# A change to a kernel

A Trainium2 kernel in Tile for eight cores. Each change is traced through the code before it is run; then its result is given, and at the end why.

## The inputs

The reference program's inputs, by name, type and shape, before any split over the cores:

~~~text
x: bfloat16 [32, 512, 512]
adj: bfloat16 [32, 512, 512]
L0_gnn_Wq: bfloat16 [512, 512]
L0_gnn_bq: bfloat16 [512]
L0_gnn_Wk: bfloat16 [512, 512]
L0_gnn_bk: bfloat16 [512]
L0_gnn_Wv: bfloat16 [512, 512]
L0_gnn_bv: bfloat16 [512]
L0_gnn_Wo: bfloat16 [512, 512]
L0_gnn_bo: bfloat16 [512]
L0_gnn_gamma: bfloat16 [512]
L0_gnn_beta: bfloat16 [512]
L1_gnn_fc_w: bfloat16 [512, 512]
L1_gnn_fc_b: bfloat16 [512]
L1_gnn_q_w: bfloat16 [1, 512]
L1_gnn_q_b: bfloat16 [1]
L1_gnn_k_w: bfloat16 [1, 512]
L1_gnn_k_b: bfloat16 [1]
~~~

## The kernel

This version passes the check below.

~~~python
import concourse.bass as bass
import concourse.tile as tile
from concourse import mybir
from concourse.libnrt import PhysicalAddress, get_dma_mask_from_physical
from concourse.masks import make_identity
from concourse.replica_groups import logical_to_physical_core_id
F32 = mybir.dt.float32
BF = mybir.dt.bfloat16
AF = mybir.ActivationFunctionType
ALU = mybir.AluOpType
PSUM = bass.MemoryType.PSUM
NB, N, D, H, DK = 4, 512, 512, 8, 64
LN_EPS, ADJ_MIN, NEG, SLOPE = 1e-5, 1e-8, 1e9, 0.01
CORE = ("core_a", "core_b", "hbm")
def input_shard_spec():
    return {"x": (CORE, None, None), "adj": (CORE, None, None)}
def kernel(tc, ins, outs):
    nc = tc.nc
    out = outs[0]
    recv = [nc.dram_tensor(f"recv{i}", [8, 128, D], BF) for i in range(4 * NB)]
    with (
        tc.sbuf_pool(name="const", bufs=1) as cp,
        tc.sbuf_pool(name="io", bufs=3) as iop,
        tc.sbuf_pool(name="l0", bufs=2) as l0,
        tc.sbuf_pool(name="l1", bufs=2) as l1,
        tc.sbuf_pool(name="hp", bufs=1) as hpool,
        tc.sbuf_pool(name="ep", bufs=2) as ep,
        tc.sbuf_pool(name="mm", bufs=2) as mmp,
        tc.sbuf_pool(name="small", bufs=2) as sp,
        tc.tile_pool(name="psqk", bufs=2, space=PSUM) as psqk,
        tc.tile_pool(name="pspv", bufs=1, space=PSUM) as pspv,
        tc.tile_pool(name="psm", bufs=3, space=PSUM) as psm,
        tc.collective(replica_groups=[list(range(8))], shared_outs=[r[:, :, :] for r in recv], sems=4 * NB) as cc,
    ):
        nc.scalar.preload_act_table_set("natural_log_exp_and_others")
        pid = nc.sync.partition_id()
        warm = cp.tile([128, 512], BF, name="warm")
        nc.vector.memset(warm[:], 0.0)
        wps = psqk.tile([128, 2, 512], F32, name="qk")
        for _ in range(12):
            nc.tensor.matmul(wps[:, 0, :], warm[:, 0:128], warm[:], start=True, stop=True)
        ident = cp.tile([128, 128], BF, name="ident")
        make_identity(nc, ident[:])
        def load_x(b):
            xs = iop.tile([128, 4, D], BF, name="xs")
            nc.sync.dma_start(out=xs[:], in_=ins["x"][b].rearrange("(t p) d -> p t d", p=128))
            return xs
        def load_a(b):
            aj = iop.tile([128, 4, N], BF, name="aj")
            nc.sync.dma_start(out=aj[:], in_=ins["adj"][b].rearrange("(t p) d -> p t d", p=128))
            return aj
        def load_w(name, tag):
            w = l1.tile([128, 4, D], BF, name=tag)
            nc.sync.dma_start(out=w[:], in_=ins[name][:, :].rearrange("(t p) d -> p t d", p=128))
            return w
        def col_bias(src, name):
            t = cp.tile([128, 4], BF, name="cb_" + name)
            nc.sync.dma_start(out=t[:], in_=src.rearrange("(t p) -> p t", p=128))
            return t
        def row_bc(src, name):
            t = cp.tile([128, src.shape[0]], BF, name="rb_" + name)
            nc.sync.dma_start(out=t[:], in_=src.unsqueeze(0).broadcast_to([128, src.shape[0]]))
            return t
        def tr_chunk(pool, src, dst, j2, post=None):
            ps = pool.tile([128, 2, 512], BF, name="ps")
            for jj in range(2):
                for i in range(4):
                    j = 2 * j2 + jj
                    nc.tensor.transpose(ps[:, jj, i * 128:(i + 1) * 128], src[:, i, j * 128:(j + 1) * 128], ident[:])
            o = dst[:, 2 * j2:2 * j2 + 2, :]
            if post is None:
                nc.vector.tensor_copy(o, ps[:])
            else:
                post(o, ps[:], 2 * j2)
        def mm4(ps, lhs, rhs):
            for c in range(4):
                nc.tensor.matmul(ps, lhs(c), rhs(c), start=c == 0, stop=c == 3)
        wT = {}
        C = {}
        B = [dict() for _ in range(NB)]
        def prep_w(pool, key, w, post=None):
            t = cp.tile([128, 4, D], BF, name="T_" + key)
            wT[key] = t
            for j2 in range(2):
                tr_chunk(pool, w, t, j2, post)
                yield
        def proj(b, pool):
            s = B[b]
            s["xT"] = l0.tile([128, 4, N], BF, name="xT")
            for j2 in range(2):
                tr_chunk(pool, s["xs"], s["xT"], j2)
                yield
            s["qT"] = l0.tile([128, 4, N], BF, name="qT")
            s["kT"] = l0.tile([128, 4, N], BF, name="kT")
            s["V"] = V = l0.tile([128, 4, H, DK + 1], BF, name="V")
            nc.gpsimd.memset(V[:, :, :, DK:DK + 1], 1.0)
            s["ajT"] = l0.tile([128, 4, N], BF, name="ajT")
            def qk(o):
                for (w, dst, bias) in (("q", s["qT"], C["bq8"]), ("k", s["kT"], C["bkf"])):
                    ps = pool.tile([128, 512], F32, name="ps")
                    mm4(ps[:], lambda c: wT[w][:, c, o * 128:(o + 1) * 128], lambda c: s["xT"][:, c, :])
                    nc.scalar.activation(dst[:, o, :], ps[:], AF.Identity, bias=bias[:, o:o + 1])
                    yield
            yield from qk(0)
            for j2 in range(2):
                tr_chunk(pool, s["aj"], s["ajT"], j2, post=lambda o, i, j: nc.vector.tensor_scalar_max(o, i, ADJ_MIN))
                yield
            for t in range(4):
                ps = pool.tile([128, 512], F32, name="ps")
                mm4(ps[:], lambda c: s["xT"][:, c, t * 128:(t + 1) * 128], lambda c: wT["v"][:, c, :])
                nc.scalar.copy(V[:, t, :, 0:DK], ps[:].rearrange("p (h d) -> p h d", h=H))
                yield
            for o in range(1, 4):
                yield from qk(o)
        def attention(b):
            s = B[b]
            s["OT"] = OT = l0.tile([128, 4, N], BF, name="OT")
            s["r"] = rall = sp.tile([128, H, 4], F32, name="rall")
            def pvs(hp, E):
                O = l0.tile([128, 4, 128], BF, name="O")
                for e in range(2):
                    h = 2 * hp + e
                    pv = pspv.tile([128, 4, DK + 1], F32, name="pv")
                    for qt in range(4):
                        for kt in range(4):
                            nc.tensor.matmul(pv[:, qt, :], E[:, kt, e, qt * 128:(qt + 1) * 128], s["V"][:, kt, h, :], start=kt == 0, stop=kt == 3)
                        if qt == 1:
                            yield
                    nc.vector.reciprocal(rall[:, h, :], pv[:, :, DK])
                    nc.vector.tensor_tensor(O[:, :, e * DK:(e + 1) * DK], pv[:, :, 0:DK],
                                            rall[:, h, :].unsqueeze(2).broadcast_to([128, 4, DK]), ALU.mult)
                    yield
                ps = psm.tile([128, 512], BF, name="ps")
                for t in range(4):
                    nc.tensor.transpose(ps[:, t * 128:(t + 1) * 128], O[:, t, :], ident[:])
                nc.vector.tensor_copy(OT[:, hp, :], ps[:])
                yield
            prev = iter(())
            for hp in range(4):
                E = ep.tile([128, 4, 2, N], BF, name="E")
                for kt in range(4):
                    ps = psqk.tile([128, 2, 512], F32, name="qk")
                    for e in range(2):
                        r = slice(64 * e, 64 * e + 64)
                        nc.tensor.matmul(ps[:, e, :], s["kT"][r, hp, kt * 128:(kt + 1) * 128], s["qT"][r, hp, :], start=True, stop=True)
                    nc.scalar.activation(E[:, kt], ps[:], AF.Exp)
                    nc.vector.tensor_tensor(E[:, kt], E[:, kt], s["ajT"][:, kt, :].unsqueeze(1).broadcast_to([128, 2, N]), ALU.mult)
                    next(prev, None)
                    yield
                old, prev = prev, pvs(hp, E)
                for _ in old:
                    pass
            for _ in prev:
                yield
        def route(src, dst):
            a, d = logical_to_physical_core_id(src), logical_to_physical_core_id(dst)
            return get_dma_mask_from_physical(a, d), d
        def send(dst, src, sem):
            for arm in tc.SwitchCoreId([mybir.EngineType.Pool], n=128):
                rank, base = arm.logical % 8, arm.logical - arm.logical % 8
                mask, d = route(arm.logical, base)
                pa = PhysicalAddress.from_phys(d, node_id=arm.node_id_4)
                cc.remote_dma(dst[rank, :, :], src, remote_sem=sem, pid=pa.pnc, routing_id=pa.rid, dma_engine_mask=mask)
                if rank == 0:
                    inc = sum(bin(route(base + r, base)[0]).count("1") for r in range(8))
                    cc.wait_inc(sem, inc, acquire=[dst[:, :, :]])
        def post_a(b, pool):
            s = B[b]
            OT = s["OT"]
            pl = pool.tile([128, 4, 4], F32, name="ps")
            for t in range(4):
                for c in range(8):
                    src = OT if c < 4 else s["xT"]
                    nc.tensor.matmul(pl[:, t, :], src[:, c % 4, t * 128:(t + 1) * 128], C["wv"][:, c, :], start=c == 0, stop=c == 7)
            qk1 = sp.tile([128, 4, 2], F32, name="qk1")
            nc.vector.tensor_tensor(qk1[:], pl[:, :, 0:2], C["hc"][:].unsqueeze(1).broadcast_to([128, 4, 2]), ALU.add)
            nc.vector.tensor_tensor(qk1[:], pl[:, :, 2:4], qk1[:], ALU.add)
            yield
            hh = hpool.tile([128, 4, D], F32, name="hh")
            st = sp.tile([128, 4, 6], F32, name="st")
            mv = sp.tile([128, 4, 2], F32, name="mv")
            for t in range(4):
                xe = mmp.tile([128, D], F32, name="xe")
                nc.gpsimd.tensor_tensor(xe[:], s["xs"][:, t, :], C["boe"][:], ALU.add)
                ps = pool.tile([128, 512], F32, name="ps")
                mm4(ps[:], lambda c: OT[:, c, t * 128:(t + 1) * 128], lambda c: wT["o"][:, c, :])
                nc.vector.tensor_tensor(hh[:, t, :], ps[:], xe[:], ALU.add)
                nc.vector.bn_stats(st[:, t, :], hh[:, t, :])
                nc.vector.bn_aggr(mv[:, t, :], st[:, t, :])
                yield
            rstd = sp.tile([128, 4], F32, name="rstd")
            nc.vector.tensor_scalar_add(rstd[:], mv[:, :, 1], LN_EPS)
            nc.scalar.activation(rstd[:], rstd[:], AF.Ln)
            nc.scalar.activation(rstd[:], rstd[:], AF.Exp, scale=-0.5)
            nmr = sp.tile([128, 4], F32, name="nmr")
            nc.vector.tensor_tensor(qk1[:], qk1[:], rstd[:].unsqueeze(2).broadcast_to([128, 4, 2]), ALU.mult)
            nc.vector.tensor_tensor(qk1[:], qk1[:], C["cst"][:].unsqueeze(1).broadcast_to([128, 4, 2]), ALU.add)
            kh = sp.tile([128, 2, 4], BF, name="kh")
            nc.vector.tensor_copy(kh[:, 0, :], qk1[:, :, 1])
            nc.vector.tensor_tensor(kh[:, 1, :], qk1[:, :, 1], kh[:, 0, :], ALU.subtract)
            nc.vector.scalar_tensor_tensor(nmr[:], mv[:, :, 0], -1.0, rstd[:], ALU.mult, ALU.mult)
            yield
            kb = pool.tile([128, 512], F32, name="ps")
            for t in range(4):
                for i in range(2):
                    nc.tensor.matmul(kb[:, t * 128:(t + 1) * 128], kh[:, i, t:t + 1].broadcast_to([128, 128]), ident[:], start=i == 0, stop=i == 1)
            kbs = hpool.tile([128, N], F32, name="kbs")
            nc.scalar.copy(kbs[:], kb[:])
            s["z"] = z = l1.tile([128, 4, D], BF, name="z")
            s["rs"] = rs = l1.tile([128, 4, D], BF, name="rs")
            s["A"] = A = l1.tile([128, 4, N], BF, name="A")
            mx = sp.tile([128, 4], F32, name="mx")
            nm = sp.tile([128, 4], F32, name="nm")
            ss = sp.tile([128, 4], F32, name="ss")
            s["rr"] = rr = sp.tile([128, 4], F32, name="rr")
            yield
            for t in range(4):
                tm = mmp.tile([128, N], F32, name="tm")
                nc.gpsimd.tensor_scalar(tm[:], s["aj"][:, t, :], -1.0, NEG, ALU.add, ALU.mult)
                kq = mmp.tile([128, N], F32, name="kq")
                nc.scalar.activation(kq[:], kbs[:], AF.Identity, bias=qk1[:, t, 0:1])
                m = mmp.tile([128, N], F32, name="m")
                nc.vector.tensor_tensor_reduce(m[:], kq[:], tm[:], 1.0, -3.0e38, ALU.add, ALU.max, mx[:, t:t + 1])
                nc.vector.scalar_tensor_tensor(nm[:, t:t + 1], mx[:, t:t + 1], SLOPE, mx[:, t:t + 1], ALU.mult, ALU.max)
                nc.vector.tensor_scalar_mul(nm[:, t:t + 1], nm[:, t:t + 1], -1.0)
                nc.vector.scalar_tensor_tensor(m[:], m[:], SLOPE, m[:], ALU.mult, ALU.max)
                nc.scalar.activation(A[:, t, :], m[:], AF.Exp, bias=nm[:, t:t + 1], accum_out=ss[:, t:t + 1])
                nc.scalar.activation(z[:, t, :], hh[:, t, :], AF.Identity, bias=nmr[:, t:t + 1], scale=rstd[:, t:t + 1])
                nc.gpsimd.tensor_tensor(rs[:, t, :], z[:, t, :], C["gam"][:], ALU.mult)
                nc.gpsimd.tensor_tensor(rs[:, t, :], rs[:, t, :], C["c0"][:], ALU.add)
                nc.vector.reciprocal(rr[:, t:t + 1], ss[:, t:t + 1])
                yield
        def post_b(b, pool):
            s = B[b]
            z, rs, A, rr = s["z"], s["rs"], s["A"], s["rr"]
            AT, GT = {}, {}
            def tr(t):
                ps = pool.tile([128, 4, 128], BF, name="ps")
                for c in range(4):
                    nc.tensor.transpose(ps[:, c, :], A[:, t, c * 128:(c + 1) * 128], ident[:])
                AT[t] = l0.tile([128, 4, 128], BF, name="AT")
                nc.vector.tensor_copy(AT[t][:], ps[:])
            def gt(t):
                ps = pool.tile([128, 4, 128], F32, name="ps")
                for hc in range(4):
                    mm4(ps[:, hc, :], lambda c: z[:, c, hc * 128:(hc + 1) * 128], lambda c: AT[t][:, c, :])
                GT[t] = l0.tile([128, 4, 128], BF, name="GT")
                nc.scalar.copy(GT[t][:], ps[:])
            def fin(t):
                ps = pool.tile([128, 512], F32, name="ps")
                mm4(ps[:], lambda c: GT[t][:, c, :], lambda c: wT["f"][:, c, :])
                ob = iop.tile([128, D], BF, name="ob")
                nc.vector.scalar_tensor_tensor(ob[:], ps[:], rr[:, t:t + 1], rs[:, t, :], ALU.mult, ALU.add)
                sl = slice(t * 128, (t + 1) * 128)
                send(recv[4 * b + t], ob[:], cc.sems[4 * b + t])
                nc.sync.dma_start(out=out[:, :, :].rearrange("(r b) n d -> r b n d", b=NB)[:, b, sl, :], in_=recv[4 * b + t][:, :, :], cond=pid == 0)
            for k in range(6):
                if k < 4:
                    tr(k)
                    yield
                if 1 <= k <= 4:
                    gt(k - 1)
                    yield
                if k >= 2:
                    fin(k - 2)
                    yield
        def late_prep(pool):
            act_copy = lambda o, i, j: nc.scalar.copy(o, i)
            yield from prep_w(pool, "o", C["won"], act_copy)
            yield from prep_w(pool, "f0", C["wfn"], act_copy)
            gcf = cp.tile([128, 4], F32, name="gcf")
            nc.vector.tensor_copy(gcf[:], C["gc"][:])
            wT["f"] = cp.tile([128, 4, D], BF, name="T_f")
            for c in range(4):
                nc.gpsimd.tensor_scalar(wT["f"][:, c, :], wT["f0"][:, c, :], gcf[:, c:c + 1], 0.0, ALU.mult, ALU.add)
            ones = cp.tile([128, 1], BF, name="ones")
            nc.vector.memset(ones[:], 1.0)
            wgb = l1.tile([128, 2, D], F32, name="rs")
            msum = cp.tile([128, 2], F32, name="msum")
            for i, nm in enumerate(("q", "k")):
                ps = pool.tile([128, 512], F32, name="ps")
                mm4(ps[:], lambda c: C["w1" + nm][:, c:c + 1].broadcast_to([128, 128]), lambda c: C["wfn"][:, c, :])
                nc.vector.scalar_tensor_tensor(wgb[:, i, :], ps[:], 1.0, C["gam"][:], ALU.mult, ALU.mult, accum_out=msum[:, i:i + 1])
                yield
            C["boe"] = boe = cp.tile([128, D], F32, name="boe")
            ps = pool.tile([128, 512], F32, name="ps")
            mm4(ps[:], lambda c: C["bv"][:, c:c + 1].broadcast_to([128, 128]), lambda c: wT["o"][:, c, :])
            nc.vector.tensor_tensor(boe[:], ps[:], C["bo"][:], ALU.add)
            yield
            c1 = mmp.tile([128, D], F32, name="m")
            ps = pool.tile([128, 512], F32, name="ps")
            mm4(ps[:], lambda c: C["btc"][:, c:c + 1].broadcast_to([128, 128]), lambda c: wT["f0"][:, c, :])
            nc.vector.tensor_tensor(c1[:], ps[:], C["fcb"][:], ALU.add)
            C["c0"] = c0 = cp.tile([128, D], F32, name="c0")
            nc.gpsimd.tensor_tensor(c0[:], c1[:], C["bet"][:], ALU.add)
            nc.vector.tensor_scalar_mul(msum[:], msum[:], 1.0 / D)
            wgh = l1.tile([128, 2, 2, D], BF, name="A")
            for i in range(2):
                nc.gpsimd.tensor_tensor(wgb[:, i, :], wgb[:, i, :], msum[:, i:i + 1].broadcast_to([128, D]), ALU.subtract)
                nc.gpsimd.tensor_copy(wgh[:, 0, i], wgb[:, i, :])
                nc.gpsimd.tensor_tensor(wgh[:, 1, i], wgb[:, i, :], wgh[:, 0, i], ALU.subtract)
            yield
            yield
            C["wv"] = wv = cp.tile([128, 8, 4], BF, name="wv")
            C["hc"] = hc = cp.tile([128, 2], F32, name="hc")
            C["cst"] = cst = cp.tile([128, 2], F32, name="cst")
            for i, nm in enumerate(("q", "k")):
                junk = mmp.tile([128, D], F32, name="kq")
                nc.vector.scalar_tensor_tensor(junk[:], C["wr" + nm][:], 1.0, c1[:], ALU.mult, ALU.mult, accum_out=cst[:, i:i + 1])
                nc.vector.tensor_tensor(cst[:, i:i + 1], cst[:, i:i + 1], C["b1" + nm][:], ALU.add)
                yield
                junk = mmp.tile([128, D], F32, name="kq")
                nc.vector.scalar_tensor_tensor(junk[:], wgb[:, i, :], 1.0, boe[:], ALU.mult, ALU.mult, accum_out=hc[:, i:i + 1])
                yield
            for _ in range(3):
                yield
            ps = pool.tile([128, 4, 4], F32, name="ps")
            for c in range(4):
                for v in range(4):
                    nc.tensor.matmul(ps[:, c, v:v + 1], wgh[0:1, v // 2, v % 2, c * 128:(c + 1) * 128], ones[0:1, :], start=True, stop=True)
            nc.vector.tensor_copy(wv[:, 4:8, :], ps[:])
            yield
            yield
            yield
            ps = pool.tile([128, 4, 2], F32, name="ps")
            for c in range(4):
                for n in range(8):
                    o, hl = n // 2, n % 2
                    nc.tensor.matmul(ps[:, c, :], C["won"][:, o, c * 128:(c + 1) * 128], wv[:, 4 + o, 2 * hl:2 * hl + 2], start=n == 0, stop=n == 7)
            nc.vector.tensor_copy(wv[:, 0:4, 0:2], ps[:])
            nc.vector.tensor_tensor(wv[:, 0:4, 2:4], ps[:], wv[:, 0:4, 0:2], ALU.subtract)
            yield
        def interleave(main, fillers, steps=20):
            fillers = [[g, n, 0] for g, n in fillers]
            for k, _ in enumerate(main):
                for f in fillers:
                    while f[2] < (k + 1) * f[1] / steps:
                        next(f[0], None)
                        f[2] += 1
            for f in fillers:
                for _ in f[0]:
                    pass
        B[0]["xs"] = load_x(0)
        wqn = load_w("L0_gnn_Wq", "A")
        wkn = load_w("L0_gnn_Wk", "A")
        bq = col_bias(ins["L0_gnn_bq"][:], "bq")
        bk = col_bias(ins["L0_gnn_bk"][:], "bk")
        B[0]["aj"] = load_a(0)
        wvn = load_w("L0_gnn_Wv", "z")
        C["bq8"] = cp.tile([128, 4], F32, name="bq8")
        nc.vector.tensor_scalar_mul(C["bq8"][:], bq[:], 0.125)
        C["bkf"] = cp.tile([128, 4], F32, name="bkf")
        nc.vector.tensor_copy(C["bkf"][:], bk[:])
        C["won"] = load_w("L0_gnn_Wo", "z")
        C["wfn"] = load_w("L1_gnn_fc_w", "rs")
        C["bv"] = col_bias(ins["L0_gnn_bv"][:], "bv")
        C["gc"] = col_bias(ins["L0_gnn_gamma"][:], "gc")
        C["btc"] = col_bias(ins["L0_gnn_beta"][:], "btc")
        C["bo"] = row_bc(ins["L0_gnn_bo"][:], "bo")
        C["gam"] = row_bc(ins["L0_gnn_gamma"][:], "gam")
        C["bet"] = row_bc(ins["L0_gnn_beta"][:], "bet")
        C["fcb"] = row_bc(ins["L1_gnn_fc_b"][:], "fcb")
        for nm in ("q", "k"):
            C["w1" + nm] = col_bias(ins[f"L1_gnn_{nm}_w"][0], "w1" + nm)
            C["wr" + nm] = row_bc(ins[f"L1_gnn_{nm}_w"][0], "wr" + nm)
            C["b1" + nm] = row_bc(ins[f"L1_gnn_{nm}_b"][:], "b1" + nm)
        def load(b):
            if b < NB:
                B[b]["xs"] = load_x(b)
                B[b]["aj"] = load_a(b)
        def chain(*gens):
            for g in gens:
                yield from g
        with tc.manual_schedule(engines={mybir.EngineType.PE}):
            p0 = proj(0, psm)
            next(p0)
            next(p0)
            for _ in prep_w(psm, "q", wqn, lambda o, i, j: nc.vector.tensor_scalar_mul(o, i, 0.125)):
                pass
            for _ in prep_w(psm, "k", wkn):
                pass
            for _ in range(4):
                next(p0)
            for _ in prep_w(psm, "v", wvn):
                pass
            load(1)
            load(2)
            interleave(attention(0), [(chain(p0, late_prep(psm)), 36), (proj(1, psm), 16)])
            interleave(attention(1), [(post_a(0, psm), 11), (proj(2, psm), 16)])
            load(3)
            interleave(attention(2), [(chain(post_b(0, psm)), 12), (post_a(1, psm), 11), (proj(3, psm), 16)])
            interleave(attention(3), [(chain(post_b(1, psm)), 12), (post_a(2, psm), 11)])
            interleave(post_a(3, psm), [(post_b(2, psm), 12)], 11)
            for _ in post_b(3, psm):
                pass
~~~

## The check

Each version is built for the chip and then run in the instruction-level simulator with its race detector on. The run must end, and the outputs must be finite and agree with the reference within bounds. A version can fail by a data race, a semaphore race, a deadlock, NaN or inf, wrong values, a read of memory that it has not written, or a refusal by the build. The simulator fills memory that was never written with NaN and refuses most reads of bytes that still belong to an earlier tile. Tile gives a tile its slot at its first write; tiles of one tag take their slots in the order in which the code first writes them, while other ready work may be reordered; a deadlock over slots is found when the kernel is built.

## Change 1, to the kernel above

~~~diff
--- before.py
+++ after.py
@@ -1,3 +1,4 @@
+import itertools
 import concourse.bass as bass
 import concourse.tile as tile
 from concourse import mybir
@@ -22,6 +23,7 @@
         tc.sbuf_pool(name="const", bufs=1) as cp,
         tc.sbuf_pool(name="io", bufs=3) as iop,
         tc.sbuf_pool(name="l0", bufs=2) as l0,
+        tc.sbuf_pool(name="obp", bufs=6) as obp,
         tc.sbuf_pool(name="l1", bufs=2) as l1,
         tc.sbuf_pool(name="hp", bufs=1) as hpool,
         tc.sbuf_pool(name="ep", bufs=2) as ep,
@@ -220,11 +222,10 @@
                 kq = mmp.tile([128, N], F32, name="kq")
                 nc.scalar.activation(kq[:], kbs[:], AF.Identity, bias=qk1[:, t, 0:1])
                 m = mmp.tile([128, N], F32, name="m")
-                nc.vector.tensor_tensor_reduce(m[:], kq[:], tm[:], 1.0, -3.0e38, ALU.add, ALU.max, mx[:, t:t + 1])
-                nc.vector.scalar_tensor_tensor(nm[:, t:t + 1], mx[:, t:t + 1], SLOPE, mx[:, t:t + 1], ALU.mult, ALU.max)
-                nc.vector.tensor_scalar_mul(nm[:, t:t + 1], nm[:, t:t + 1], -1.0)
-                nc.vector.scalar_tensor_tensor(m[:], m[:], SLOPE, m[:], ALU.mult, ALU.max)
-                nc.scalar.activation(A[:, t, :], m[:], AF.Exp, bias=nm[:, t:t + 1], accum_out=ss[:, t:t + 1])
+                nc.vector.tensor_tensor_reduce(m[:], kq[:], tm[:], -1.0, 3.0e38, ALU.add, ALU.min, mx[:, t:t + 1])
+                nc.vector.scalar_tensor_tensor(nm[:, t:t + 1], mx[:, t:t + 1], SLOPE, mx[:, t:t + 1], ALU.mult, ALU.min)
+                nc.vector.scalar_tensor_tensor(m[:], m[:], SLOPE, m[:], ALU.mult, ALU.min)
+                nc.scalar.activation(A[:, t, :], m[:], AF.Exp, bias=nm[:, t:t + 1], scale=-1.0, accum_out=ss[:, t:t + 1])
                 nc.scalar.activation(z[:, t, :], hh[:, t, :], AF.Identity, bias=nmr[:, t:t + 1], scale=rstd[:, t:t + 1])
                 nc.gpsimd.tensor_tensor(rs[:, t, :], z[:, t, :], C["gam"][:], ALU.mult)
                 nc.gpsimd.tensor_tensor(rs[:, t, :], rs[:, t, :], C["c0"][:], ALU.add)
@@ -249,7 +250,7 @@
             def fin(t):
                 ps = pool.tile([128, 512], F32, name="ps")
                 mm4(ps[:], lambda c: GT[t][:, c, :], lambda c: wT["f"][:, c, :])
-                ob = iop.tile([128, D], BF, name="ob")
+                ob = obp.tile([128, D], BF, name="ob")
                 nc.vector.scalar_tensor_tensor(ob[:], ps[:], rr[:, t:t + 1], rs[:, t, :], ALU.mult, ALU.add)
                 sl = slice(t * 128, (t + 1) * 128)
                 send(recv[4 * b + t], ob[:], cc.sems[4 * b + t])
@@ -372,24 +373,30 @@
             for g in gens:
                 yield from g
         with tc.manual_schedule(engines={mybir.EngineType.PE}):
-            p0 = proj(0, psm)
-            next(p0)
-            next(p0)
+            pj = proj(0, psm)
+            next(pj)
+            next(pj)
             for _ in prep_w(psm, "q", wqn, lambda o, i, j: nc.vector.tensor_scalar_mul(o, i, 0.125)):
                 pass
             for _ in prep_w(psm, "k", wkn):
                 pass
             for _ in range(4):
-                next(p0)
+                next(pj)
             for _ in prep_w(psm, "v", wvn):
                 pass
             load(1)
             load(2)
-            interleave(attention(0), [(chain(p0, late_prep(psm)), 36), (proj(1, psm), 16)])
-            interleave(attention(1), [(post_a(0, psm), 11), (proj(2, psm), 16)])
-            load(3)
-            interleave(attention(2), [(chain(post_b(0, psm)), 12), (post_a(1, psm), 11), (proj(3, psm), 16)])
-            interleave(attention(3), [(chain(post_b(1, psm)), 12), (post_a(2, psm), 11)])
-            interleave(post_a(3, psm), [(post_b(2, psm), 12)], 11)
-            for _ in post_b(3, psm):
+            for b in range(NB):
+                if b == 1:
+                    load(3)
+                fill = [(pj, 22 if b == 0 else 11)]
+                if b == 0:
+                    fill.append((late_prep(psm), 20))
+                else:
+                    fill.append((chain(post_a(b - 1, psm), post_b(b - 1, psm)), 23))
+                if b + 1 < NB:
+                    pj = proj(b + 1, psm)
+                    fill.append((itertools.islice(pj, 10), 10))
+                interleave(attention(b), fill)
+            for _ in chain(post_a(NB - 1, psm), post_b(NB - 1, psm)):
                 pass
~~~

### Trace

1. The diff, hunk by hunk.
 - `import itertools`: a name for `islice`.
 - `obp`, `bufs=6`: `ob` tiles ([128, 512] BF, 1 KiB) move there from `iop`, which gave them 3 slots.
 - Softmax of `post_a`: sign flip. `tensor_tensor_reduce` with scale -1.0, start 3.0e38 and `ALU.min`; `nm` by `min`, the negation removed; `Exp` with `scale=-1.0`. Touches `m`, `mx`, `nm`, `A`, `ss`.
 - `fin`: `ob` from `obp`; `recv` and `cc.sems` indices unchanged.
 - Driver: `p0` becomes `pj`; one loop over `b` with fillers `(pj, 22 or 11)`, `late_prep` at 20 or `chain(post_a, post_b)` at 23, and `islice(proj(b + 1), 10)` at 10. `load(3)` moves ahead of `attention(1)`. Touches the order of every `psm`, `l0`, `l1` and `io` tile.

2. Space. `iop` loses 3 × 1 KiB and `obp` gains 6 × 1 KiB, so the growth is 3 KiB. Rough sum per partition: const 36, io 24, l0 54, obp 6, l1 24, hp 10, ep 16, mm 16 KiB, about 187 KiB with small tiles. The Trainium skill gives about 208 KiB usable in SBUF. PSUM is unchanged: `psqk` 2 × 2 banks, `pspv` 1, `psm` 3, making 8. Space closes.

3. Sign flip. Let u = kq + tm and M = max u. With a product by -1.0 after the add, `m` = -u and `mx` = min(-u) = -M. Then `nm` = min(-0.01M, -M) = -max(0.01M, M), the old negated value. `m` becomes min(-0.01u, -u) = -leaky(u), and `Exp` of `-1.0 * m + nm` gives leaky(u) - leaky(M). The old scale was 1.0, so the printed lines do not show whether the scale acts before or after `ALU.add`. That point stays open. All operands remain in SBUF on VectorE and ScalarE.

4. `ob` and the semaphores. `send(recv[4 * b + t], ob[:], cc.sems[4 * b + t])` keeps one buffer and one semaphore per (b, t). `inc` is unchanged. More `ob` slots only lengthen the time before reuse. Nothing new opens here.

5. `load(3)` before `attention(1)`. `xs` has 3 slots, so batch 3 takes the slot of batch 0, whose last reader is the `xe` line of `post_a(0)`; `aj` of batch 0 is last read by the `tm` line. Both lie in `attention(1)`'s filler, later in the code. Is that a cycle? The reads need `OT`, `C["boe"]` and `hh`, none of which needs batch 3, and `proj(3)` first runs during `attention(2)`. The load can be deferred until the release, so no cycle is visible.

6. `l0` slots. `xT` of batch 2 takes batch 0's slot during `attention(1)`. At k = 0 the fillers run in list order: `pj` once; the chain twice (23/20 = 1.15), emitting the `pl` matmuls, which are the last readers of `xT` 0; then `islice` once, the transposes for `xT` 2. The PE order therefore puts the readers first. `AT` and `GT` have two slots and `gt(k - 1)` follows `tr(k)`. `A`, `z` and `rs` of a batch are consumed by `post_b` before the next `post_a` in the chain. No cycle over slots appears.

7. How far is `proj(0)` when `attention(0)` begins? Its yields are 2 for `xT`, 2 for `qk(0)`, 2 for `ajT`, 4 for `V`, then q1, k1, q2, k2, q3, k3: 16. Two `next(pj)` and four more leave it paused after the second `ajT` yield. Remaining calls: 1 to 4 emit `V` t = 0..3, 5 emits q for o = 1, 6 emits k for o = 1, 7 and 8 o = 2, 9 and 10 o = 3.

8. When does `attention(0)` need them? Each `kt` yields once, so k = 0..3 is `hp` 0 and k = 4 opens `hp` 1. `interleave` advances `main` first and the fillers afterwards. The matmul at k = 4 reads `s["kT"][r, 1, 0:128]` and `s["qT"][r, 1, :]`, so calls 5 and 6 must be made by the end of k = 3.

9. The pace is `while f[2] < (k + 1) * f[1] / steps` with `f[1] = 22`.
 - k = 0: bound 1.1, 2 calls.
 - k = 1: bound 2.2, 3 calls.
 - k = 2: bound 3.3, 4 calls.
 - k = 3: bound 4.4, 5 calls.
 So q for o = 1 is emitted, but k for o = 1 is call 6, made after `main` at k = 4 (bound 5.5). The old driver had 36: at k = 3 the bound was 7.2, 8 calls, so k1 was written.

10. Can anything else fill `kT[:, 1, :]` first? The only writer is `nc.scalar.activation(dst[:, o, :], ps[:], AF.Identity, bias=bias[:, o:o + 1])` in `qk`. The PE is under `manual_schedule`, so its order is code order, and the dependency tracking makes a later write follow an earlier read. The matmul is therefore not held back for call 6. `kT` of batch 0 is the first tile in its slot, already placed by the o = 0 write, so partitions 0..127 of chunk 1 hold never-written memory at the read.

11. Remaining trips. For b = 0, `hp` 2 needs 8 calls by k = 7: bound 8.8, 9 calls. `hp` 3 needs 10 by k = 11: satisfied. For b ≥ 1, `islice(pj, 10)` stops after `V`, leaving 6. By k = 3 the bound 2.2 gives 3 of the 2 needed, by k = 7 4.4 gives 5 of 4, by k = 11 6.6 gives 7 of 6. Only `hp` 1 of batch 0 is short, by one call.

12. Weighing. No slot cycle or space refusal was found, so the build is expected to finish. The early read of `kT[:, 1, 0:128]` happens on every schedule, before any output. The unwritten bytes hold NaN; the fault's direct form is a read of memory never written. The scale order of step 3 comes later and is moot. The forecast is a failure by an unwritten read.

Verdict before the run: it reads memory that it has not written, or goes out of bounds (chance of passing: 4 in 100).

### Result

The version read memory that it had not written, or went out of bounds.

~~~text
concourse.bass_interp.WorkerFailure: Worker process crashed during simulation: 1 (exit code 1), 2 (exit code 1), 3 (exit code 1), 4 (exit code 1), 5 (exit code 1), 6 (exit code 1), 7 (exit code 1), 8 (exit code 1)
Worker 1 raised RuntimeError: Attempt to read data for sbuf tensor kT_270 (id: 36) accessed memory that's uninitialized
(The other workers' errors are in this exception's `raised`, and on stderr.)
~~~

## Trying a fix

Steps 7 to 10 found this: the message's uninitialized `kT_270` is batch 0's `kT`, whose chunk 1 `attention(0)` reads at k = 4 with only 5 `pj` calls made. The pace must exceed 25 to give the sixth; 26 keeps the new driver.

~~~diff
--- before.py
+++ after.py
@@ -390,5 +390,5 @@
                 if b == 1:
                     load(3)
-                fill = [(pj, 22 if b == 0 else 11)]
+                fill = [(pj, 26 if b == 0 else 11)]
                 if b == 0:
                     fill.append((late_prep(psm), 20))
~~~

At k = 3 the bound becomes 4 * 26 / 20 = 5.2, so six calls are made and k for o = 1 is written before k = 4. Eight are made by k = 5 and ten by k = 7, ahead of `hp` 2 and 3. No tile or space is added. The open risk is the one the fault hid: whether -1.0 in `tensor_tensor_reduce` scales the sum or only one operand, which could give wrong values. Chance of passing: 85 in 100.

The patched version passed the check.

The run confirms that pace 26 closes the early read of `kT`, and that no other fault stops the kernel in the simulator; the patched version was not run on a chip. The patch cures the fault and gives up no part of the change: only batch 0's projection calls come earlier among the steps of `attention(0)`. Two more `next(pj)` between `prep_w` of `v` and the loop over `b` would be another place to mend; they must stand after that `prep_w`, since they emit `V` and read `wT["v"]`. No run tested that.

## Why change 1 failed

Dependencies follow the order in which the code emits the accesses, so a read emitted ahead of its writer cannot wait for it. Before the change, 36 kept the writer first: 8 calls by k = 3. The failing version would harm a chip too (not run): the program itself multiplies whatever bytes lie in that SBUF chunk. That the chunk is `kT` of batch 0 follows from the trace of the loops; the message gives only the tensor name.

The trace in hindsight. Steps 7 to 9 decided it, and a recount gives the same calls, with 9 by k = 7 as in step 11. The pass of the patched version shows, for the simulator, that the sign-flipped `tensor_tensor_reduce` gives right values. It also bears out steps 2, 5 and 6 there: space, the earlier `load(3)` and the slots of `l0` raised no fault. Step 12 named no second fault, and none showed.

To carry over. When a driver that paces generators is given new counts, recount for each main step how many filler calls have been made before it, and compare that with the call that writes the chunk the step reads.
